# A change to a kernel

A Trainium2 kernel in raw Bass. Each change is traced through the code before it is run; then its result is given, and at the end why.

## The inputs

From the reference program:

~~~python
kernel_name = 'mk_cond_resid_d4_seqx_r2_8e0f27'
~~~

The reference program's inputs, by name, type and shape:

~~~text
x: float32 [4, 1024, 512]
cond_1024: float32 [4, 512]
L0_cond_Wx: float32 [512, 512]
L0_cond_Wh: float32 [512, 512]
L0_cond_b: float32 [512]
L1_cond_conv_b: float32 [512]
L1_cond_Wp: float32 [512, 128]
L1_cond_bp: float32 [128]
L1_cond_Ws: float32 [512, 64]
L1_cond_bs: float32 [64]
L1_cond_A_log: float32 [64]
L1_cond_dt_log: float32 [64]
L1_cond_Wo: float32 [64, 512]
L1_cond_bo: float32 [512]
L2_cond_Wx: float32 [512, 2048]
L2_cond_Wh: float32 [512, 2048]
L2_cond_b: float32 [2048]
L3_cond_base_layer: float32 [512, 512]
L3_cond_w1: float32 [512, 512]
L3_cond_b1: float32 [512]
L3_cond_w2: float32 [512, 8192]
L3_cond_b2: float32 [8192]
L3_cond_ln_g: float32 [512]
L3_cond_ln_b: float32 [512]
~~~

## The kernel

This version passes the check below. Parts that the changes do not touch are left out, as marked.

~~~python
import numpy as np
import concourse.bass as bass
from concourse import mybir
from contextlib import ExitStack
F32 = mybir.dt.float32
F16 = mybir.dt.float16
U32 = mybir.dt.uint32
ALU = mybir.AluOpType
ACT = mybir.ActivationFunctionType
AX = mybir.AxisListType
RMAX = bass.bass_isa.ReduceOp.max
P = 128
NB, T, D = 4, 1024, 512
CT = 32
NCH = T // CT
TOK = NB * CT
KB = D // P
QC = 32
NQ = P // QC
G = 4
GB = G * KB
NS = 64
TAPS = 4
RANK = 8
LN_EPS = 1e-5
H_SCALE = 4096.0
R_SCALE = 8192.0
NH = 2
HB = KB // NH
HG = G * HB
HW = HG * QC
RW = KB * QC
LO = 16
XS = 2 * LO
PIECES = [(0, 14), (14, 24), (24, 30), (30, 32)]
W2C = 512
W2R = 2 * D * RANK // W2C
WQ = W2C // NQ
DP = WQ // RANK
W2BUFS = 4
VROWS = 56
XT_STEP = 0
OUT_STEPS = [1, 2, 6, 13]
CONV_STEPS = [0, 1, 2, 2]
SSM_STEP = 3
HOLD_STEPS = [11, 30, 31]
L0_STEP = 7
RECIP_STEP = 7
RECIP_CUTS = [0, 40, 88, TOK]
SCAN_STEP = 11
WO_STEP = 12
ARRIVE_STEP = 20
L2_STEP = 14
L2_MM = 4
L2_ALL = GB * KB
W1_STEP = 1
GELU_STEP = 2
W2_STEP = 4
LMAX_STEP = 2
LMAX_W = 1024
LMAX_N = KB * G * D // LMAX_W
LSCALE_STEP = LMAX_STEP + LMAX_N
LSPLIT_STEP = LSCALE_STEP + 3
H0_STEPS = [LSPLIT_STEP + G * (k + 1) for k in range(KB)]
SSM_PREP_STEP = H0_STEPS[-1] + 1
LAYER_STEP = H0_STEPS[-1] + 5
def l2_last_step(g):
    return L2_STEP + (KB * KB * (g + 1) - 1) // L2_MM
def chunk_work(i):
    return dict(rnn=0 <= i < NCH, l0=i >= 0 and i + 1 < NCH, l0_after=i >= 0 and i + 2 < NCH, mid=1 <= i <= NCH,
                lstm=2 <= i <= NCH + 1, out=3 <= i <= NCH + 2)
FIRST_FULL, LAST_FULL = 4, NCH - 3
assert (LAST_FULL + 1 - FIRST_FULL) % 2 == 0
HEAD = list(range(0, FIRST_FULL))
TAIL = list(range(LAST_FULL + 1, NCH + 3))
def resid_stack_kernel(nc, x, cond, l0_Wx, l0_Wh, l0_b, conv_b, Wp, bp, Ws, bs, A_log, dt_log, Wo, bo,
                       l2_Wx, l2_Wh, l2_b, base, w1, b1, w2, b2, ln_g, ln_b, out):
    ctx = ExitStack()
    with ctx:
        def sb(name, shape, dt=F32):
            return ctx.enter_context(nc.sbuf_tensor(name, shape, dt))
        def pb(name):
            return ctx.enter_context(nc.psum_tensor(name, [P, 512], F32))
        def sem(name):
            return ctx.enter_context(nc.semaphore(name))
        stage = sb("stage", [P, 3 * 2048])
        def reuse(at):
            return stage[:, at * KB * TOK:(at + 1) * KB * TOK]
        whl = sb("lstm_Wh_parts", [P, KB, NH, 2, NQ, HW], F16)
        whr = sb("rnn_Wh_parts", [P, KB, 2, NQ, RW], F16)
        wxl = sb("lstm_Wx", [P, KB, G * D])
        wxr = sb("rnn_Wx", [P, KB, D])
        wp = sb("ssm_Wp", [P, KB, 2 * NS])
        ws = sb("ssm_Ws", [P, KB, NS])
        wo = sb("ssm_Wo", [NS, D])
        layer = sb("layer_plus_2I", [P, NB, KB, D])
        vrow = sb("vector_rows", [VROWS, P])
        nrow = sb("state_rows", [5, NS])
        b2r = sb("b2_rows", [W2R * NQ, WQ])
        vecT = sb("vectors", [P, VROWS])
        nvec = sb("state_vectors", [NS, 5])
        condT = vecT[:, 0:KB * NB].rearrange("p (n k) -> p k n", k=KB)
# ... lines 103 to 113 left out
        ident = sb("ident", [P, P])
# ... lines 115 to 121 left out
        lmax = sb("lstm_max_pieces", [P, LMAX_N])
        def hidden(v):
            return v.rearrange("p (b t n) -> p b t n", b=KB, t=CT)
        HALO = TAPS - 1
        xrow = sb("x_rows", [P, D])
# ... lines 127 to 153 left out
        states = st_.rearrange("p (t n) -> p t n", n=NB)
        st0 = sb("state0", [NS, NB])
        spw = sb("softplus_work", [NS, 8, 2])
        whl32 = layer[:, :, :, :].rearrange("p n k d -> p (n k d)").rearrange("p (k n) -> p k n", k=KB)
        w2s = [wxl[:, (q + 1) % W2BUFS, :].rearrange("p (k n) -> p k n", k=KB) for q in range(W2BUFS)]
        whr32 = wxl[:, 0, :].rearrange("p (k n) -> p k n", k=KB)
        xl_flat = [t[:, :, :, :].rearrange("p t g n -> p (t g n)") for t in xl]
        w1s = xl_flat[1].rearrange("p (k n) -> p k n", k=KB)
        xw = xl_flat[0].rearrange("p (e r a d) -> p e r a d", e=2, r=RANK, d=DP)
        xab = sb("x_a", [RANK, NB, D])
        xbb = xl_flat[1][0:RANK, :].rearrange("p (n d) -> p n d", n=NB)
        baseI = layer[:, NB - 1, :, :]
        crow, lnc, lnq = [t[0:NB, :, :, :].rearrange("p b t n -> p (b t n)") for t in (x2, x2s[0], x3s[0])]
        stat = sb("ln_stat", [NB, 8])
        aeT = sb("aeT", [P, KB, QC])
        hmT = sb("hmT", [P, KB, QC])
        hm_arg = sb("hm_arg", [P, KB, QC])
        psL0, psL1, psR, psOut, psX, psS, psA, psB = [pb(n) for n in
            ("ps_lstm0", "ps_lstm1", "ps_rnn", "ps_out", "ps_x", "ps_ssm", "ps_lstm_in_a", "ps_lstm_in_b")]
        psL = (psL0, psL1)
        psI = psA
        d_rnnw, d_rnnx, d_x0, d_rows, d_crow, d_lstmw, d_w1, d_wx, d_ssm, d_xab, d_base = [sem(n) for n in
            ("d_rnnw", "d_rnnx", "d_x0", "d_rows", "d_crow", "d_lstmw", "d_w1", "d_wx", "d_ssm", "d_xab", "d_base")]
        d_w2 = [sem(f"d_w2_{q}") for q in range(W2BUFS)]
        q_id, q_vec, q_cleared = [sem(n) for n in ("q_id", "vec_chain", "cleared")]
        (rows_mm, x0_mm, x0_t, xr0_mm, rmax, rmax_all, r_scaled, r_hi, r_split, rnn_h0_mm, ln_var, ln_std, ln_rows, ln_mm, ln_t,
         w1_mm, hm_t, hm_ready, w2_mm, xw_ready, lmax_s, lmax_all, l_scaled, l_src, l_hi0, l_split, lstm_h0_mm, ab_exp,
         ssm_consts, layer_mm, layer_ready) = [sem(n) for n in (
            "rows_mm", "x0_mm", "x0_ready", "xr0_mm", "rnn_max", "rnn_max_all", "rnn_scaled", "rnn_hi", "rnn_split", "rnn_h0_mm",
            "ln_var", "ln_std", "ln_rows", "ln_mm", "ln_ready", "w1_mm", "hm_arg_ready", "hm_ready", "w2_mm", "xw_ready", "lstm_max",
            "lstm_max_all", "lstm_scaled", "lstm_src", "lstm_hi0", "lstm_split", "lstm_h0_mm", "ab_exp", "ssm_consts",
            "layer_mm", "layer_ready")]
        arrive = sem("engines_arrived")
        x_arrived = sem("x_arrived")
# ... lines 188 to 200 left out
        block = ctx.enter_context(nc.Block())
        def rows(w):
            return w.rearrange("(k p) n -> p k n", p=P)
        def pipeline(eng, body):
            for i in HEAD:
                body(i, i % 2, i, chunk_work(i), chunk_work(i - 1))
            with nc.Fori(FIRST_FULL, LAST_FULL, 2, engines=[eng.engine], hint_back_edge=True) as i:
                for h in range(2):
                    body(i + h, (FIRST_FULL + h) % 2, None, chunk_work(FIRST_FULL + h), chunk_work(FIRST_FULL + 1))
            for i in TAIL:
                body(i, i % 2, i, chunk_work(i), chunk_work(i - 1))
        def next_chunk(eng, name):
            eng.wait_ge(go[name], 1)
            eng.sem_clear(go[name])
        @block.sync
        def _(sp):
            x_v = x.rearrange("n (i t) d -> i n t d", t=CT)
            out_v = out.rearrange("n (i t) d -> i n t d", t=CT)
            w2v = w2.rearrange("(k p) (q n) -> q p k n", p=P, n=W2C)
            def load_w2(q):
                sp.dma_start(w2s[q % W2BUFS], w2v[q]).then_inc(d_w2[q % W2BUFS], 16)
            sp.dma_start(whr32, rows(l0_Wh)).then_inc(d_rnnw, 16)
            sp.dma_start(xrow[:, :], x_v[0]).then_inc(d_x0, 16)
            sp.dma_start(wxr[:, :, :], rows(l0_Wx)).then_inc(d_rnnx, 16)
            sp.dma_start(whl32, rows(l2_Wh)).then_inc(d_lstmw, 16)
            sp.dma_start(w1s, rows(w1)).then_inc(d_w1, 16)
            for q in range(W2BUFS - 1):
                load_w2(q)
            sp.dma_start(b2r[:, :], b2.rearrange("(r n) -> r n", n=WQ)).then_inc(d_ssm, 16)
            sp.dma_start(wp[:, :, :], rows(Wp)).then_inc(d_ssm, 16)
            sp.dma_start(ws[:, :, :], rows(Ws)).then_inc(d_ssm, 16)
            sp.dma_start(wo[:, :], Wo[:, :]).then_inc(d_ssm, 16)
            def body(i, par, known, w, _p):
                S = sets[par]
                if w["l0_after"]:
                    sp.wait_ge(S["xT_mm"], 1)
                    sp.dma_start(xrow[:, :], x_v[i + 2]).then_inc(S["next_x_arrived"], 16)
                if known == 0:
                    sp.wait_ge(r_split, KB)
                    sp.wait_ge(rnn_h0_mm, 1)
                    for q in range(W2BUFS - 1, W2R):
                        if q >= W2BUFS:
                            sp.wait_ge(w2_mm, q - W2BUFS + 1)
                        load_w2(q)
                    sp.wait_ge(w2_mm, W2R)
                    sp.dma_start(wxl[:, :, :], rows(l2_Wx)).then_inc(d_wx, 16)
                    sp.wait_ge(w1_mm, 1)
                    sp.wait_ge(xw_ready, W2R)
                    for e, dst in ((0, xab[:, :, :]), (1, xbb)):
                        for q in range(NQ):
                            for n in range(NB):
                                sp.dma_start(dst[:, n, :].rearrange("r (a q d) -> r a q d", q=NQ, d=DP)[:, :, q, :],
                                             xw[QC * q + n:QC * q + n + 1, e, :, :, :]).then_inc(d_xab, 16)
                if known == 1:
                    sp.wait_ge(l_split, KB * G)
                    sp.wait_ge(lstm_h0_mm, KB)
                    sp.dma_start(baseI, rows(base)).then_inc(d_base, 16)
                if w["out"]:
                    sp.wait_ge(S["out_ready"], 1)
                    for n in range(NB):
                        sp.dma_start(out_v[i - 3, n], orow[CT * n:CT * (n + 1), :]).then_inc(S["out_stored"], 16)
                    sp.wait_ge(S["out_stored"], 16 * NB)
                sp.wait_ge(arrive, 4)
                sp.sem_clear(set_range[1 - par])
                sp.sem_clear(arrive)
                for e in go.values():
                    sp.sem_inc(e, 1)
            sp.wait_ge(x0_mm, 1)
            sp.dma_start(xrow[:, :], x_v[1]).then_inc(x_arrived, 16)
            pipeline(sp, body)
        @block.gpsimd
        def _(pool):
            nc.gpsimd.memset(ident[:, :], 0.0).then_inc(q_id, 1)
            pool.wait_ge(q_id, 1)
            nc.gpsimd.affine_select(out=ident[:, :], in_=ident[:, :], compare_op=ALU.not_equal, fill=1.0, base=0,
# ... lines 276 to 278 left out
            def body(_i, par, known, w, p):
                S, S_last = sets[par], sets[1 - par]
                n = [0]
                def step(ins):
                    n[0] += 1
                    ins.then_inc(S["pool_done"], 1)
                    pool.wait_ge(S["pool_done"], n[0])
                Q = nc.gpsimd
                def fill(s):
                    for h in range(NH):
                        if s >= 2:
                            pool.wait_ge(S[f"lstm_summed{h}"], s - 1)
                        elif p["lstm"]:
                            pool.wait_ge(S_last[f"lstm_summed{h}"], CT - 1 + s)
                        Q.tensor_copy(tr[h][s % 2][:, :, XS:XS + NB],
                                      xl[par][:, s, h * HG:(h + 1) * HG, :]).then_inc(S[f"lstm_in_ready{h}"], 1)
                def fill_rnn(s):
                    if s >= 2:
                        pool.wait_ge(S["rnn_summed"], s - 1)
                    else:
                        if p["rnn"]:
                            pool.wait_ge(S_last["rnn_summed"], CT - 1 + s)
                        if s == 0 and p["l0"]:
                            pool.wait_ge(S_last["l0_ready"], KB)
                        if s == 0 and known == 0:
                            pool.wait_ge(x0_t, 1 + KB)
                    Q.tensor_copy(tr_r[s % 2][:, :, XS:XS + NB], xr[par][:, :, s, :]).then_inc(S["rnn_x_filled"], 1)
                def convolve(b):
                    pool.wait_ge(S["tap_ready"], TAPS * (b + 1))
                    for k in range(1, TAPS):
                        ins = Q.tensor_tensor(conv[:, b, :, :], conv[:, b, :, :], taps[k - 1][:, b, :, :], ALU.add)
                        if k < TAPS - 1:
                            step(ins)
                    ins.then_inc(S["conv_ready"], 1)
                def series(c, last=False):
                    step(Q.tensor_scalar(pol_b, pol_a, c, None, ALU.add))
                    step(Q.tensor_tensor(pol_a, pol_b, sr if last else qr, ALU.mult))
                def residuals(a, z, par=par, w=w, S=S):
                    ts = slice(a, z)
                    if w["rnn"]:
                        pool.wait_ge(S["rnn_tanh"], z)
                        Q.tensor_tensor(x1T[par][:, :, HALO + a:HALO + z, :], xT[par][:, :, ts, :], hr[:, :, ts, :], ALU.add
                                        ).then_inc(S["x1_ready"], 1)
                    if w["lstm"]:
                        for h in range(NH):
                            pool.wait_ge(S[f"lstm_h_ready{h}"], z)
                        Q.tensor_tensor(x3s[par][:, :, ts, :], x2s[par][:, :, ts, :], hl[:, :, ts, :], ALU.add
                                        ).then_inc(S["x3_ready"], 1)
# ... lines 327 to 386 left out
        def _(act):
# ... lines 388 to 395 left out
            act.dma_start(vrow[48:52, :], row(ln_g, P)).then_inc(d_rows, 16)
            act.dma_start(vrow[52:56, :], row(ln_b, P)).then_inc(d_rows, 16)
            act.dma_start(nrow[0:2, :], row(bp, NS)).then_inc(d_rows, 16)
            act.dma_start(nrow[2:3, :], row(bs, NS)).then_inc(d_rows, 16)
            act.dma_start(nrow[3:4, :], row(A_log, NS)).then_inc(d_rows, 16)
            act.dma_start(nrow[4:5, :], row(dt_log, NS)).then_inc(d_rows, 16)
            act.wait_ge(ln_var, 1)
            nc.scalar.activation(stat[:, 3:4], stat[:, 2:3], ACT.Sqrt).then_inc(ln_std, 1)
            act.wait_ge(x0_mm, 1)
            nc.scalar.activation(xT[0].rearrange("p b t n -> p b n t"),
                                 psX[:, :].rearrange("p (b n t) -> p b n t", b=KB, n=NB), ACT.Identity).then_inc(x0_t, 1)
            act.wait_ge(r_scaled, 1)
            for k in range(KB):
                nc.scalar.activation(whr[:, k, 0, :, :].rearrange("p j (b c) -> p j b c", b=KB),
                                     whr32[:, k, :].rearrange("p (b j c) -> p j b c", b=KB, c=QC),
# ... lines 411 to 419 left out
            A = nc.scalar
            def body(_i, par, known, w, p):
                S, S_last = sets[par], sets[1 - par]
                def hidden_layer():
                    act.wait_ge(hm_t, 1)
                    for m in range(KB):
                        A.activation(hmT[:, m, 0:NB], hm_arg[:, m, 0:NB], ACT.Gelu, bias=b1T[:, m:m + 1]).then_inc(hm_ready, 1)
                def low_rank_rows(q):
                    act.wait_ge(w2_mm, q + 1)
                    A.activation(xw[:, q // (W2R // 2), :, q % (W2R // 2), :],
                                 (psB, psOut)[q % 2][:, 0:WQ].rearrange("p (d r) -> p r d", r=RANK), ACT.Copy).then_inc(xw_ready, 1)
                def lstm_weights(u):
                    k, g = u // G, u % G
                    src = whl32[:, k, g * D:(g + 1) * D]
                    if u == 0:
                        act.wait_ge(l_scaled, 1)
                    A.activation(src, src, ACT.Identity, scale=lgate[:, g // (G - 1):g // (G - 1) + 1]).then_inc(l_src, 1)
                    act.wait_ge(l_src, u + 1)
                    A.activation(whl[:, k, 0, 0, :, g * HB * QC:(g + 1) * HB * QC].rearrange("p j (b c) -> p j b c", b=HB),
                                 src.rearrange("p (h b j c) -> p h j b c", h=NH, b=HB, j=NQ)[:, 0], ACT.Copy).then_inc(l_hi0, 1)
                def gates(h, s):
                    act.wait_ge(S[f"lstm_summed{h}"], s + 1)
                    A.activation(gate[h][:, 0:G, :].rearrange("p g q -> p (g q)"), arg[h][:, :, :].rearrange("p g n -> p (g n)"),
                                 ACT.Tanh, scale=gate_scale).then_inc(S[f"lstm_gated{h}"], 1)
                def tanh_cell(h, s):
                    act.wait_ge(S[f"lstm_cell{h}"], s + 1)
                    A.activation(tc[h][:, :], cell[h], ACT.Tanh, scale=0.5).then_inc(S[f"lstm_tanhc{h}"], 1)
                def conv_taps(a, z):
                    for u in range(a, z):
                        b, k = u // TAPS, u % TAPS
                        A.activation(conv[:, b, :, :] if k == 0 else taps[k - 1][:, b, :, :], x1T[1 - par][:, b, k:k + CT, :],
                                     ACT.Identity, scale=condT[:, b, k:k + 1],
                                     bias=b_conv[:, b:b + 1] if k == 0 else 0.0).then_inc(S["tap_ready"], 1)
                for s in range(CT):
# ... lines 454 to 465 left out
                    if known == 0:
                        if s == GELU_STEP:
                            hidden_layer()
                        if W2_STEP <= s < W2_STEP + W2R:
                            low_rank_rows(s - W2_STEP)
                        if LSPLIT_STEP <= s < LSPLIT_STEP + KB * G:
                            lstm_weights(s - LSPLIT_STEP)
                        if s == SSM_PREP_STEP:
                            A.activation(spw[:, 0, :], ab, ACT.Abs).then_inc(ab_exp, 1)
                            act.wait_ge(ab_exp, 1)
                            A.activation(spw[:, 1, :], spw[:, 0, :], ACT.Exp, scale=-1.0).then_inc(ab_exp, 1)
# ... lines 477 to 529 left out
        def _(vec):
            n = [0]
            def prep(ins, wait=True):
                n[0] += 1
                ins.then_inc(q_vec, 1)
                if wait:
                    vec.wait_ge(q_vec, n[0])
            V = nc.vector
            CLEAR = [hrs[:, :, :], hls[:, :, :], cell[0], cell[1], st0[:, :], x1T[0][:, :, :, :], psL0[:, :], psL1[:, :], psR[:, :],
# ... lines 539 to 552 left out
            def scales(e, hs):
                prep(V.tensor_scalar(wpow[:, e:e + 1], wmaxa[:, e:e + 1], 1e-18, None, ALU.max))
                prep(V.tensor_scalar(wpow[:, e:e + 1].bitcast(U32), wpow[:, e:e + 1].bitcast(U32), 0x7F800000, None, ALU.bitwise_and))
                prep(V.tensor_scalar(wscale[:, e:e + 1].bitcast(U32), wpow[:, e:e + 1].bitcast(U32), 0x7F800000, None, ALU.bitwise_xor))
                prep(V.tensor_scalar(wscale[:, e:e + 1], wscale[:, e:e + 1], 4096.0, None, ALU.mult), wait=False)
                prep(V.tensor_scalar(unscale[:, e:e + 1], wpow[:, e:e + 1], 0.5 / 4096.0 / hs, None, ALU.mult))
# ... lines 559 to 583 left out
            def prepare(r):
                if r == W1_STEP:
                    vec.wait_ge(w1_mm, 1)
                    V.transpose(hm_arg[:, :, :], psB[:, 0:RW].rearrange("p (g c) -> p g c", c=QC)).then_inc(hm_t, 1)
                if LMAX_STEP <= r < LMAX_STEP + LMAX_N:
                    u = r - LMAX_STEP
                    if u == 0:
                        vec.wait_ge(d_lstmw, 16)
                    prep(V.tensor_reduce(lmax[:, u:u + 1], whl32.rearrange("p k n -> p (k n)")[:, LMAX_W * u:LMAX_W * (u + 1)],
                                         AX.X, ALU.max, apply_absolute_value=True), wait=(u == LMAX_N - 1))
                    if u == LMAX_N - 1:
                        V.tensor_reduce(wmax[:, 1:2], lmax[:, :], AX.X, ALU.max).then_inc(lmax_s, 1)
                if r == LSCALE_STEP + 1:
                    vec.wait_ge(lmax_all, 1)
                    scales(1, H_SCALE)
                if r == LSCALE_STEP + 2:
                    prep(V.tensor_scalar(lgate[:, 0:1], wscale[:, 1:2], 0.25, None, ALU.mult), wait=False)
                    V.tensor_scalar(lgate[:, 1:2], wscale[:, 1:2], 0.5, None, ALU.mult).then_inc(l_scaled, 1)
                    vec.wait_ge(l_scaled, 1)
                    prep(V.tensor_scalar(xscale[:, 1:2], wscale[:, 1:2], H_SCALE, None, ALU.mult), wait=False)
                    prep(V.tensor_scalar(xscale[:, 0:1], wscale[:, 1:2], 0.5 * H_SCALE, None, ALU.mult))
                    for g in range(G):
                        prep(V.tensor_scalar(b_lsc[:, :, g, :], b_lstm[:, g * KB:(g + 1) * KB].rearrange("p (h b) -> p h b", h=NH),
                                             xscale[:, g // (G - 1):g // (G - 1) + 1], None, ALU.mult), wait=(g == G - 1))
                if LSPLIT_STEP <= r < LSPLIT_STEP + KB * G:
                    u = r - LSPLIT_STEP
                    k, g = u // G, u % G
                    s4 = whl32[:, k, g * D:(g + 1) * D].rearrange("p (h b j c) -> p h j b c", h=NH, b=HB, j=NQ)
                    hi0, lo0, hi1, lo1 = [whl[:, k, h, e, :, g * HB * QC:(g + 1) * HB * QC].rearrange("p j (b c) -> p j b c", b=HB)
                                          for h in range(NH) for e in range(2)]
                    vec.wait_ge(l_src, u + 1)
                    prep(V.tensor_copy(hi1, s4[:, 1]))
                    V.tensor_tensor(lo1, s4[:, 1], hi1, ALU.subtract)
                    vec.wait_ge(l_hi0, u + 1)
                    V.tensor_tensor(lo0, s4[:, 0], hi0, ALU.subtract).then_inc(l_split, 1)
                if r == SSM_PREP_STEP:
                    prep(V.tensor_scalar(spw[:, 2, :], ab, 0.0, None, ALU.max))
                    vec.wait_ge(ab_exp, 2)
                    softplus(V, prep, spw[:, 2, :], spw[:, 1, :], spw[:, 3, :], spw[:, 3, :], spw[:, 4, :], spw[:, 5, :],
                             spw[:, 6, :], spw[:, 7, :], spt[:, :])
                    prep(V.tensor_tensor(decay1[:, :], spt[:, 0:1], spt[:, 1:2], ALU.mult))
                    prep(V.tensor_scalar(decay1[:, :], decay1[:, :], -1.0, 1.0, ALU.mult, ALU.add))
                    prep(V.memset(decay[:, :], 1.0))
                    V.tensor_scalar(decay[:, :], decay[:, :], decay1[:, :], None, ALU.mult).then_inc(ssm_consts, 1)
                if r == LAYER_STEP:
                    vec.wait_ge(d_base, 16)
                    vec.wait_ge(q_id, 2)
                    for b in range(KB):
                        d = baseI[:, b, P * b:P * (b + 1)]
                        prep(V.scalar_tensor_tensor(out=d, in0=ident[:, :], scalar=2.0, in1=d, op0=ALU.mult, op1=ALU.add), wait=(b == KB - 1))
                if LAYER_STEP < r <= LAYER_STEP + NB * KB:
                    u = r - LAYER_STEP - 1
                    vec.wait_ge(layer_mm, u + 1)
                    V.tensor_tensor(layer[:, u // KB, u % KB, :], (psOut, psB)[u % 2][:, :], baseI[:, u % KB, :], ALU.add
                                    ).then_inc(layer_ready, 1)
# ... lines 639 to 641 left out
                def mark(ins):
                    n[0] += 1
                    ins.then_inc(S["vec_done"], 1)
                    return n[0]
                def half(t, h):
                    return t[:, h * HB:(h + 1) * HB]
                def transpose(h, s):
                    if known == 2 and s == 0:
                        vec.wait_ge(lstm_h0_mm, KB)
                    vec.wait_ge(S[f"lstm_mm{h}"], s + 1)
                    return mark(V.transpose(tr[h][s % 2][:, :, 0:QC], psL[h][:, 0:HW].rearrange("p (g c) -> p g c", c=QC)))
                def reduce(h, s, at):
                    vec.wait_ge(S[f"lstm_in_ready{h}"], s + 1)
                    vec.wait_ge(S["vec_done"], at)
                    three = tr[h][s % 2][:, :, :].rearrange("p g (s n) -> p g s n", n=NB)[:, :, 0:XS // NB + 1:LO // NB, :]
                    V.tensor_reduce(arg[h][:, :, :], three.rearrange("p g s n -> p g n s"), AX.X, ALU.add
                                    ).then_inc(S[f"lstm_summed{h}"], 1)
                def products(h, s):
                    vec.wait_ge(S[f"lstm_gated{h}"], s + 1)
                    return mark(V.scalar_tensor_tensor(out=prod[h][:, :, :], in0=gate[h][:, 0:2, :], scalar=1.0,
                                                       in1=gate[h][:, G - 1:G + 1, :], op0=ALU.add, op1=ALU.mult))
                def new_cell(h, at):
                    vec.wait_ge(S["vec_done"], at)
                    V.scalar_tensor_tensor(out=cell[h], in0=prod[h][:, 1, :], scalar=0.5, in1=prod[h][:, 0, :],
                                           op0=ALU.mult, op1=ALU.add).then_inc(S[f"lstm_cell{h}"], 1)
                def out_gate(h):
                    return mark(V.tensor_scalar(o_s[h][:, :], gate[h][:, 2, :], 1.0, H_SCALE, ALU.add, ALU.mult))
                def new_h(h, s, o_at):
                    vec.wait_ge(S[f"lstm_tanhc{h}"], s + 1)
                    vec.wait_ge(S["vec_done"], o_at)
                    o3 = o_s[h][:, :].rearrange("p (b n) -> p b n", b=HB)
                    t3 = tc[h][:, :].rearrange("p (b n) -> p b n", b=HB)
                    at = mark(V.tensor_tensor(half(hl, h)[:, :, s, :], o3, t3, ALU.mult))
                    return at, o3, t3
                def hi_part(h, o3, t3):
                    return mark(V.tensor_tensor(half(hls, h)[:, :, 0:NB], o3, t3, ALU.mult))
                def lo_part(h, s, at):
                    vec.wait_ge(S["vec_done"], at)
                    V.tensor_tensor(half(hls, h)[:, :, LO:LO + NB], half(hl, h)[:, :, s, :], half(hls, h)[:, :, 0:NB], ALU.subtract
                                    ).then_inc(S[f"lstm_h_ready{h}"], 1)
# ... lines 682 to 696 left out
                def transpose_rnn(s):
                    if known == 0 and s == 0:
                        vec.wait_ge(rnn_h0_mm, 1)
                    vec.wait_ge(S["rnn_mm"], s + 1)
                    return mark(V.transpose(tr_r[s % 2][:, :, 0:QC], psR[:, 0:RW].rearrange("p (g c) -> p g c", c=QC)))
                def reduce_rnn(s, at):
                    vec.wait_ge(S["rnn_x_filled"], s + 1)
                    vec.wait_ge(S["vec_done"], at)
                    three = tr_r[s % 2][:, :, :].rearrange("p g (s n) -> p g s n", n=NB)[:, :, 0:XS // NB + 1:LO // NB, :]
                    V.tensor_reduce(arg_r[:, :, :], three.rearrange("p g s n -> p g n s"), AX.X, ALU.add).then_inc(S["rnn_summed"], 1)
# ... lines 707 to 750 left out
        @block.tensor
        def _(pe):
            mm = nc.tensor.matmul
            pe.wait_ge(q_id, 2)
            pe.wait_ge(d_x0, 16)
            for b in range(KB):
                last = x_transpose(mm, xrow, psX, ident, b)
            last.then_inc(x0_mm, 1)
            pe.wait_ge(d_rows, 16 * 12)
            mm(psS[:, 0:VROWS], vrow[:, :], ident[0:VROWS, 0:VROWS], start=True, stop=True).then_inc(rows_mm, 1)
            mm(psS[0:NS, VROWS:VROWS + 5], nrow[:, :], ident[0:5, 0:5], start=True, stop=True).then_inc(rows_mm, 1)
            pe.wait_ge(x0_t, 1)
            pe.wait_ge(d_rnnx, 16)
            for m in range(KB):
                for k in range(KB):
# ... lines 766 to 769 left out
            for k in range(KB):
                last = mm(psS[:, 64 + NB * k:64 + NB * (k + 1)], lnc[:, P * k:P * (k + 1)], ident[0:NB, 0:NB], start=True, stop=True)
            last.then_inc(ln_mm, 1)
            def prepare(r):
                if r == W1_STEP:
                    pe.wait_ge(d_w1, 16)
                    pe.wait_ge(ln_t, KB)
                    pe.wait_ge(x0_t, 1 + KB)
                    for k in range(KB):
                        for j in range(NQ):
                            last = mm(psB[QC * j:QC * (j + 1), 0:RW], aeT[:, k, :], w1s[:, k, :].rearrange("p (b j c) -> p j b c", j=NQ, c=QC)[:, j],
                                      start=(k == 0), stop=(k == KB - 1), tile_position=(0, QC * j))
                    last.then_inc(w1_mm, 1)
                if W2_STEP <= r < W2_STEP + W2R:
                    q = r - W2_STEP
                    if q == 0:
                        pe.wait_ge(hm_ready, KB)
                        pe.wait_ge(d_ssm, 16 * 4)
                    if q >= 2:
                        pe.wait_ge(xw_ready, q - 1)
                    pe.wait_ge(d_w2[q % W2BUFS], 16 * (q // W2BUFS + 1))
                    out_ = (psB, psOut)[q % 2]
                    for k in range(KB):
                        for c in range(NQ):
                            mm(out_[QC * c:QC * (c + 1), 0:WQ], hmT[:, k, :], w2s[q % W2BUFS][:, k, WQ * c:WQ * (c + 1)],
                               start=(k == 0), stop=False, tile_position=(0, QC * c))
                    for c in range(NQ):
                        pick = ident[0:W2R * NQ, q * NQ + c:q * NQ + c + 1].to_broadcast([W2R * NQ, QC])
                        last = mm(out_[QC * c:QC * (c + 1), 0:WQ], pick, b2r[:, :], start=False, stop=True, tile_position=(0, QC * c))
                    last.then_inc(w2_mm, 1)
                if r in H0_STEPS:
                    k = H0_STEPS.index(r)
                    pe.wait_ge(l_src, G * (k + 1))
                    w5 = whl32[:, k, :].rearrange("p (g h b j c) -> p h j g b c", g=G, h=NH, b=HB, j=NQ)
                    for h in range(NH):
                        for j in range(NQ):
                            last = mm(psL[h][QC * j:QC * j + LO + NB, 0:HW], cond_l[:, k, :], w5[:, h, j],
                                      start=(k == 0), stop=(k == KB - 1), tile_position=(0, QC * j))
                    last.then_inc(lstm_h0_mm, 1)
                if LAYER_STEP <= r < LAYER_STEP + NB * KB:
                    u = r - LAYER_STEP
                    if u == 0:
                        pe.wait_ge(d_xab, 16 * 2 * NQ * NB)
                    if u >= 2:
                        pe.wait_ge(layer_ready, u - 1)
                    w_ = xab[:, u // KB, P * (u % KB):P * (u % KB + 1)]
                    mm((psOut, psB)[u % 2][:, :], w_, xbb[:, u // KB, :], start=True, stop=True).then_inc(layer_mm, 1)
            def body(_i, par, known, w, p):
                S, S_last = sets[par], sets[1 - par]
                for s in range(CT):
# ... lines 820 to 825 left out
                        def products(h, k, parts=(0, 1)):
                            for e in parts:
                                for j in range(NQ):
                                    ins = mm(psL[h][QC * j:QC * j + LO + NB, 0:HW], hls[:, k, :], whl[:, k, h, e, j, :],
                                             start=(k == 0 and e == 0), stop=(k == KB - 1 and e == 1), tile_position=(0, QC * j))
                            return ins
# ... lines 832 to 890 left out
                    if w["mid"] and SSM_STEP <= s < SSM_STEP + 3:
                        c = (2, 0, 1)[s - SSM_STEP]
                        if c == 2:
                            if known == 1:
                                pe.wait_ge(d_ssm, 16 * 4)
                            pe.wait_ge(S_last["x1_ready"], len(PIECES))
                        if c == 0:
                            pe.wait_ge(S["conv_ready"], KB)
# ... lines 899 to 912 left out
                        if s == L0_STEP + KB - 1:
                            last.then_inc(S["l0_mm"], 1)
                    if s in HOLD_STEPS:
                        for _ in range(3):
                            mm(psS[:, 3 * TOK:4 * TOK], ident[:, :], ident[:, :], start=True, stop=True)
                    if w["mid"] and s == WO_STEP:
                        pe.wait_ge(S["y_ready"], 1)
                        for b in range(KB):
# ... lines 921 to 945 left out
def x_transpose(mm, xrow, psX, ident, b):
    w_ = xrow[:, P * b:P * (b + 1)]
    return mm(psX[:, TOK * b:TOK * (b + 1)], w_, ident[:, :], start=True, stop=True)
def rnn_in(mm, wxr, xT, psI, m, k):
    w_ = wxr[:, k, P * m:P * (m + 1)]
    return mm(psI[:, TOK * m:TOK * (m + 1)], w_, xT[:, k, :, :].rearrange("p t n -> p (t n)"),
              start=(k == 0), stop=(k == KB - 1))
# ... lines 953 to 958 left out
    link(V.scalar_tensor_tensor(out=pb_, in0=pa, scalar=1.0 / 13, in1=q, op0=ALU.add, op1=ALU.mult))
    link(V.scalar_tensor_tensor(out=pa, in0=pb_, scalar=1.0 / 11, in1=q, op0=ALU.add, op1=ALU.mult))
    link(V.scalar_tensor_tensor(out=pb_, in0=pa, scalar=1.0 / 9, in1=q, op0=ALU.add, op1=ALU.mult))
    link(V.scalar_tensor_tensor(out=pa, in0=pb_, scalar=1.0 / 7, in1=q, op0=ALU.add, op1=ALU.mult))
    link(V.scalar_tensor_tensor(out=pb_, in0=pa, scalar=1.0 / 5, in1=q, op0=ALU.add, op1=ALU.mult))
    link(V.scalar_tensor_tensor(out=pa, in0=pb_, scalar=1.0 / 3, in1=q, op0=ALU.add, op1=ALU.mult))
    link(V.scalar_tensor_tensor(out=pb_, in0=pa, scalar=1.0, in1=s, op0=ALU.add, op1=ALU.mult))
    link(V.scalar_tensor_tensor(out=out, in0=pb_, scalar=2.0, in1=zmax, op0=ALU.mult, op1=ALU.add))
N_CLEAR = 13
_INS = ['x', 'cond_1024', 'L0_cond_Wx', 'L0_cond_Wh', 'L0_cond_b', 'L1_cond_conv_b', 'L1_cond_Wp', 'L1_cond_bp',
# ... lines 969 to 971 left out
def kernel(**inputs):
# ... lines 973 to 976 left out
    for name in _INS:
        a = np.ascontiguousarray(inputs[name])
        arrays[f"in_{name}"] = a
        args.append(nc.dram_tensor(f"in_{name}", a.shape, mybir.dt.from_np(a.dtype), kind="ExternalInput").ap())
    out = nc.dram_tensor("out_0", (NB, T, D), F32, kind="ExternalOutput").ap()
# ... lines 982 to 985 left out
~~~

## The check

Each version is built for the chip and then run in the instruction-level simulator with its race detector on. The run must end, and the outputs must be finite and agree with the reference within bounds. A version can fail by a data race, a semaphore race, a deadlock, NaN or inf, wrong values, a read of memory that it has not written, or a refusal by the build. The simulator fills memory that was never written with NaN and refuses most reads of bytes that still belong to an earlier tile.

## Change 1, to the kernel above

~~~diff
--- before.py
+++ after.py
@@ -33,11 +33,12 @@
 LO = 16
 XS = 2 * LO
 PIECES = [(0, 14), (14, 24), (24, 30), (30, 32)]
-W2C = 512
-W2R = 2 * D * RANK // W2C
+W2C = 2048
+W2G = 2 * D * RANK // W2C
+W2N = W2G * KB
 WQ = W2C // NQ
 DP = WQ // RANK
-W2BUFS = 4
+W2BUFS = 3
 VROWS = 56
 XT_STEP = 0
 OUT_STEPS = [1, 2, 6, 13]
@@ -55,7 +56,7 @@
 L2_ALL = GB * KB
 W1_STEP = 1
 GELU_STEP = 2
-W2_STEP = 4
+W2_STEPS = [5 + -(-5 * q // 4) for q in range(W2N)]
 LMAX_STEP = 2
 LMAX_W = 1024
 LMAX_N = KB * G * D // LMAX_W
@@ -63,7 +64,8 @@
 LSPLIT_STEP = LSCALE_STEP + 3
 H0_STEPS = [LSPLIT_STEP + G * (k + 1) for k in range(KB)]
 SSM_PREP_STEP = H0_STEPS[-1] + 1
-LAYER_STEP = H0_STEPS[-1] + 5
+LAYER_STEP = W2_STEPS[-1] + 7
+FIRST_HOLD = 6
 def l2_last_step(g):
     return L2_STEP + (KB * KB * (g + 1) - 1) // L2_MM
 def chunk_work(i):
@@ -96,7 +98,7 @@
         layer = sb("layer_plus_2I", [P, NB, KB, D])
         vrow = sb("vector_rows", [VROWS, P])
         nrow = sb("state_rows", [5, NS])
-        b2r = sb("b2_rows", [W2R * NQ, WQ])
+        b2r = sb("b2_rows", [W2G * NQ, WQ])
         vecT = sb("vectors", [P, VROWS])
         nvec = sb("state_vectors", [NS, 5])
         condT = vecT[:, 0:KB * NB].rearrange("p (n k) -> p k n", k=KB)
@@ -154,11 +156,11 @@
         states = st_.rearrange("p (t n) -> p t n", n=NB)
         st0 = sb("state0", [NS, NB])
         spw = sb("softplus_work", [NS, 8, 2])
-        whl32 = layer[:, :, :, :].rearrange("p n k d -> p (n k d)").rearrange("p (k n) -> p k n", k=KB)
-        w2s = [wxl[:, (q + 1) % W2BUFS, :].rearrange("p (k n) -> p k n", k=KB) for q in range(W2BUFS)]
-        whr32 = wxl[:, 0, :].rearrange("p (k n) -> p k n", k=KB)
+        whl32 = wxl
         xl_flat = [t[:, :, :, :].rearrange("p t g n -> p (t g n)") for t in xl]
         w1s = xl_flat[1].rearrange("p (k n) -> p k n", k=KB)
+        w2s = [layer[:, q, :, :].rearrange("p k d -> p (k d)") for q in range(W2BUFS)]
+        whr32 = layer[:, W2BUFS - 1, :, :]
         xw = xl_flat[0].rearrange("p (e r a d) -> p e r a d", e=2, r=RANK, d=DP)
         xab = sb("x_a", [RANK, NB, D])
         xbb = xl_flat[1][0:RANK, :].rearrange("p (n d) -> p n d", n=NB)
@@ -172,16 +174,16 @@
             ("ps_lstm0", "ps_lstm1", "ps_rnn", "ps_out", "ps_x", "ps_ssm", "ps_lstm_in_a", "ps_lstm_in_b")]
         psL = (psL0, psL1)
         psI = psA
-        d_rnnw, d_rnnx, d_x0, d_rows, d_crow, d_lstmw, d_w1, d_wx, d_ssm, d_xab, d_base = [sem(n) for n in
-            ("d_rnnw", "d_rnnx", "d_x0", "d_rows", "d_crow", "d_lstmw", "d_w1", "d_wx", "d_ssm", "d_xab", "d_base")]
+        d_rnnw, d_rnnx, d_x0, d_rows, d_crow, d_lstmw, d_w1, d_wx, d_ssm, d_xab, d_base, d_b2 = [sem(n) for n in
+            ("d_rnnw", "d_rnnx", "d_x0", "d_rows", "d_crow", "d_lstmw", "d_w1", "d_wx", "d_ssm", "d_xab", "d_base", "d_b2")]
         d_w2 = [sem(f"d_w2_{q}") for q in range(W2BUFS)]
         q_id, q_vec, q_cleared = [sem(n) for n in ("q_id", "vec_chain", "cleared")]
         (rows_mm, x0_mm, x0_t, xr0_mm, rmax, rmax_all, r_scaled, r_hi, r_split, rnn_h0_mm, ln_var, ln_std, ln_rows, ln_mm, ln_t,
-         w1_mm, hm_t, hm_ready, w2_mm, xw_ready, lmax_s, lmax_all, l_scaled, l_src, l_hi0, l_split, lstm_h0_mm, ab_exp,
+         w1_mm, hm_t, hm_ready, w2_mm, xw_ready, lmax_s, lmax_all, l_scaled, l_src, l_hi, l_split, lstm_h0_mm, ab_exp,
          ssm_consts, layer_mm, layer_ready) = [sem(n) for n in (
             "rows_mm", "x0_mm", "x0_ready", "xr0_mm", "rnn_max", "rnn_max_all", "rnn_scaled", "rnn_hi", "rnn_split", "rnn_h0_mm",
             "ln_var", "ln_std", "ln_rows", "ln_mm", "ln_ready", "w1_mm", "hm_arg_ready", "hm_ready", "w2_mm", "xw_ready", "lstm_max",
-            "lstm_max_all", "lstm_scaled", "lstm_src", "lstm_hi0", "lstm_split", "lstm_h0_mm", "ab_exp", "ssm_consts",
+            "lstm_max_all", "lstm_scaled", "lstm_src", "lstm_hi", "lstm_split", "lstm_h0_mm", "ab_exp", "ssm_consts",
             "layer_mm", "layer_ready")]
         arrive = sem("engines_arrived")
         x_arrived = sem("x_arrived")
@@ -204,7 +206,7 @@
         def pipeline(eng, body):
             for i in HEAD:
                 body(i, i % 2, i, chunk_work(i), chunk_work(i - 1))
-            with nc.Fori(FIRST_FULL, LAST_FULL, 2, engines=[eng.engine], hint_back_edge=True) as i:
+            with nc.Fori(FIRST_FULL, LAST_FULL, 2, engines=[eng.engine], hint_back_edge=True, head_slot={eng.engine: 0}) as i:
                 for h in range(2):
                     body(i + h, (FIRST_FULL + h) % 2, None, chunk_work(FIRST_FULL + h), chunk_work(FIRST_FULL + 1))
             for i in TAIL:
@@ -216,20 +218,17 @@
         def _(sp):
             x_v = x.rearrange("n (i t) d -> i n t d", t=CT)
             out_v = out.rearrange("n (i t) d -> i n t d", t=CT)
-            w2v = w2.rearrange("(k p) (q n) -> q p k n", p=P, n=W2C)
             def load_w2(q):
-                sp.dma_start(w2s[q % W2BUFS], w2v[q]).then_inc(d_w2[q % W2BUFS], 16)
+                g, k = q // KB, q % KB
+                sp.dma_start(w2s[q % W2BUFS], w2[P * k:P * (k + 1), W2C * g:W2C * (g + 1)]).then_inc(d_w2[q % W2BUFS], 16)
+            sp.dma_start(xrow[:, :], x_v[0]).then_inc(d_x0, 16)
             sp.dma_start(whr32, rows(l0_Wh)).then_inc(d_rnnw, 16)
-            sp.dma_start(xrow[:, :], x_v[0]).then_inc(d_x0, 16)
             sp.dma_start(wxr[:, :, :], rows(l0_Wx)).then_inc(d_rnnx, 16)
-            sp.dma_start(whl32, rows(l2_Wh)).then_inc(d_lstmw, 16)
+            sp.wait_ge(d_rows, 16 * 12)
             sp.dma_start(w1s, rows(w1)).then_inc(d_w1, 16)
+            sp.dma_start(whl32[:, :, :], rows(l2_Wh)).then_inc(d_lstmw, 16)
             for q in range(W2BUFS - 1):
                 load_w2(q)
-            sp.dma_start(b2r[:, :], b2.rearrange("(r n) -> r n", n=WQ)).then_inc(d_ssm, 16)
-            sp.dma_start(wp[:, :, :], rows(Wp)).then_inc(d_ssm, 16)
-            sp.dma_start(ws[:, :, :], rows(Ws)).then_inc(d_ssm, 16)
-            sp.dma_start(wo[:, :], Wo[:, :]).then_inc(d_ssm, 16)
             def body(i, par, known, w, _p):
                 S = sets[par]
                 if w["l0_after"]:
@@ -238,23 +237,24 @@
                 if known == 0:
                     sp.wait_ge(r_split, KB)
                     sp.wait_ge(rnn_h0_mm, 1)
-                    for q in range(W2BUFS - 1, W2R):
+                    for q in range(W2BUFS - 1, W2N):
                         if q >= W2BUFS:
                             sp.wait_ge(w2_mm, q - W2BUFS + 1)
                         load_w2(q)
-                    sp.wait_ge(w2_mm, W2R)
-                    sp.dma_start(wxl[:, :, :], rows(l2_Wx)).then_inc(d_wx, 16)
+                    sp.dma_start(baseI, rows(base)).then_inc(d_base, 16)
+                    sp.dma_start(wp[:, :, :], rows(Wp)).then_inc(d_ssm, 16)
+                    sp.dma_start(ws[:, :, :], rows(Ws)).then_inc(d_ssm, 16)
+                    sp.dma_start(wo[:, :], Wo[:, :]).then_inc(d_ssm, 16)
                     sp.wait_ge(w1_mm, 1)
-                    sp.wait_ge(xw_ready, W2R)
                     for e, dst in ((0, xab[:, :, :]), (1, xbb)):
+                        sp.wait_ge(xw_ready, W2G // 2 * (e + 1))
                         for q in range(NQ):
                             for n in range(NB):
                                 sp.dma_start(dst[:, n, :].rearrange("r (a q d) -> r a q d", q=NQ, d=DP)[:, :, q, :],
                                              xw[QC * q + n:QC * q + n + 1, e, :, :, :]).then_inc(d_xab, 16)
-                if known == 1:
-                    sp.wait_ge(l_split, KB * G)
+                    sp.wait_ge(l_split, NH * KB * G)
                     sp.wait_ge(lstm_h0_mm, KB)
-                    sp.dma_start(baseI, rows(base)).then_inc(d_base, 16)
+                    sp.dma_start(wxl[:, :, :], rows(l2_Wx)).then_inc(d_wx, 16)
                 if w["out"]:
                     sp.wait_ge(S["out_ready"], 1)
                     for n in range(NB):
@@ -265,8 +265,6 @@
                 sp.sem_clear(arrive)
                 for e in go.values():
                     sp.sem_inc(e, 1)
-            sp.wait_ge(x0_mm, 1)
-            sp.dma_start(xrow[:, :], x_v[1]).then_inc(x_arrived, 16)
             pipeline(sp, body)
         @block.gpsimd
         def _(pool):
@@ -399,11 +397,14 @@
             act.dma_start(nrow[2:3, :], row(bs, NS)).then_inc(d_rows, 16)
             act.dma_start(nrow[3:4, :], row(A_log, NS)).then_inc(d_rows, 16)
             act.dma_start(nrow[4:5, :], row(dt_log, NS)).then_inc(d_rows, 16)
+            act.dma_start(b2r[:, :], row(b2, WQ)).then_inc(d_b2, 16)
             act.wait_ge(ln_var, 1)
             nc.scalar.activation(stat[:, 3:4], stat[:, 2:3], ACT.Sqrt).then_inc(ln_std, 1)
             act.wait_ge(x0_mm, 1)
             nc.scalar.activation(xT[0].rearrange("p b t n -> p b n t"),
                                  psX[:, :].rearrange("p (b n t) -> p b n t", b=KB, n=NB), ACT.Identity).then_inc(x0_t, 1)
+            act.dma_start(xrow[:, :], x.rearrange("n (i t) d -> i n t d", t=CT)[1]).then_inc(x_arrived, 16)
+            nc.scalar.activation(stat[:, 6:7], stat[:, 2:3], ACT.Tanh).then_inc(ln_std, 1)
             act.wait_ge(r_scaled, 1)
             for k in range(KB):
                 nc.scalar.activation(whr[:, k, 0, :, :].rearrange("p j (b c) -> p j b c", b=KB),
@@ -424,10 +425,10 @@
                     act.wait_ge(hm_t, 1)
                     for m in range(KB):
                         A.activation(hmT[:, m, 0:NB], hm_arg[:, m, 0:NB], ACT.Gelu, bias=b1T[:, m:m + 1]).then_inc(hm_ready, 1)
-                def low_rank_rows(q):
-                    act.wait_ge(w2_mm, q + 1)
-                    A.activation(xw[:, q // (W2R // 2), :, q % (W2R // 2), :],
-                                 (psB, psOut)[q % 2][:, 0:WQ].rearrange("p (d r) -> p r d", r=RANK), ACT.Copy).then_inc(xw_ready, 1)
+                def low_rank_rows(g):
+                    act.wait_ge(w2_mm, KB * (g + 1))
+                    A.activation(xw[:, g // (W2G // 2), :, g % (W2G // 2), :],
+                                 (psB, psOut)[g % 2][:, 0:WQ].rearrange("p (d r) -> p r d", r=RANK), ACT.Copy).then_inc(xw_ready, 1)
                 def lstm_weights(u):
                     k, g = u // G, u % G
                     src = whl32[:, k, g * D:(g + 1) * D]
@@ -435,8 +436,9 @@
                         act.wait_ge(l_scaled, 1)
                     A.activation(src, src, ACT.Identity, scale=lgate[:, g // (G - 1):g // (G - 1) + 1]).then_inc(l_src, 1)
                     act.wait_ge(l_src, u + 1)
-                    A.activation(whl[:, k, 0, 0, :, g * HB * QC:(g + 1) * HB * QC].rearrange("p j (b c) -> p j b c", b=HB),
-                                 src.rearrange("p (h b j c) -> p h j b c", h=NH, b=HB, j=NQ)[:, 0], ACT.Copy).then_inc(l_hi0, 1)
+                    for h in range(NH):
+                        A.activation(whl[:, k, h, 0, :, g * HB * QC:(g + 1) * HB * QC].rearrange("p j (b c) -> p j b c", b=HB),
+                                     src.rearrange("p (h b j c) -> p h j b c", h=NH, b=HB, j=NQ)[:, h], ACT.Copy).then_inc(l_hi, 1)
                 def gates(h, s):
                     act.wait_ge(S[f"lstm_summed{h}"], s + 1)
                     A.activation(gate[h][:, 0:G, :].rearrange("p g q -> p (g q)"), arg[h][:, :, :].rearrange("p g n -> p (g n)"),
@@ -466,8 +468,8 @@
                     if known == 0:
                         if s == GELU_STEP:
                             hidden_layer()
-                        if W2_STEP <= s < W2_STEP + W2R:
-                            low_rank_rows(s - W2_STEP)
+                        if s in W2_STEPS and W2_STEPS.index(s) % KB == KB - 1:
+                            low_rank_rows(W2_STEPS.index(s) // KB)
                         if LSPLIT_STEP <= s < LSPLIT_STEP + KB * G:
                             lstm_weights(s - LSPLIT_STEP)
                         if s == SSM_PREP_STEP:
@@ -589,7 +591,7 @@
                     u = r - LMAX_STEP
                     if u == 0:
                         vec.wait_ge(d_lstmw, 16)
-                    prep(V.tensor_reduce(lmax[:, u:u + 1], whl32.rearrange("p k n -> p (k n)")[:, LMAX_W * u:LMAX_W * (u + 1)],
+                    prep(V.tensor_reduce(lmax[:, u:u + 1], whl32[:, :, :].rearrange("p k n -> p (k n)")[:, LMAX_W * u:LMAX_W * (u + 1)],
                                          AX.X, ALU.max, apply_absolute_value=True), wait=(u == LMAX_N - 1))
                     if u == LMAX_N - 1:
                         V.tensor_reduce(wmax[:, 1:2], lmax[:, :], AX.X, ALU.max).then_inc(lmax_s, 1)
@@ -611,11 +613,10 @@
                     s4 = whl32[:, k, g * D:(g + 1) * D].rearrange("p (h b j c) -> p h j b c", h=NH, b=HB, j=NQ)
                     hi0, lo0, hi1, lo1 = [whl[:, k, h, e, :, g * HB * QC:(g + 1) * HB * QC].rearrange("p j (b c) -> p j b c", b=HB)
                                           for h in range(NH) for e in range(2)]
-                    vec.wait_ge(l_src, u + 1)
-                    prep(V.tensor_copy(hi1, s4[:, 1]))
-                    V.tensor_tensor(lo1, s4[:, 1], hi1, ALU.subtract)
-                    vec.wait_ge(l_hi0, u + 1)
+                    vec.wait_ge(l_hi, NH * u + 1)
                     V.tensor_tensor(lo0, s4[:, 0], hi0, ALU.subtract).then_inc(l_split, 1)
+                    vec.wait_ge(l_hi, NH * u + 2)
+                    V.tensor_tensor(lo1, s4[:, 1], hi1, ALU.subtract).then_inc(l_split, 1)
                 if r == SSM_PREP_STEP:
                     prep(V.tensor_scalar(spw[:, 2, :], ab, 0.0, None, ALU.max))
                     vec.wait_ge(ab_exp, 2)
@@ -751,7 +752,11 @@
         @block.tensor
         def _(pe):
             mm = nc.tensor.matmul
+            def hold(n, bank=psS):
+                for _ in range(n):
+                    mm(bank[:, 3 * TOK:4 * TOK], ident[:, :], ident[:, :], start=True, stop=True)
             pe.wait_ge(q_id, 2)
+            hold(FIRST_HOLD, psOut)
             pe.wait_ge(d_x0, 16)
             for b in range(KB):
                 last = x_transpose(mm, xrow, psX, ident, b)
@@ -759,6 +764,7 @@
             pe.wait_ge(d_rows, 16 * 12)
             mm(psS[:, 0:VROWS], vrow[:, :], ident[0:VROWS, 0:VROWS], start=True, stop=True).then_inc(rows_mm, 1)
             mm(psS[0:NS, VROWS:VROWS + 5], nrow[:, :], ident[0:5, 0:5], start=True, stop=True).then_inc(rows_mm, 1)
+            hold(FIRST_HOLD, psOut)
             pe.wait_ge(x0_t, 1)
             pe.wait_ge(d_rnnx, 16)
             for m in range(KB):
@@ -770,6 +776,11 @@
             for k in range(KB):
                 last = mm(psS[:, 64 + NB * k:64 + NB * (k + 1)], lnc[:, P * k:P * (k + 1)], ident[0:NB, 0:NB], start=True, stop=True)
             last.then_inc(ln_mm, 1)
+            def light(r):
+                s = r % CT
+                if r < CT:
+                    return r > 0 and s != XT_STEP and r not in W2_STEPS and r not in H0_STEPS and not L0_STEP <= s < L0_STEP + KB
+                return s > SSM_STEP + 8 and s < L2_STEP and s != WO_STEP and r >= LAYER_STEP + NB * KB
             def prepare(r):
                 if r == W1_STEP:
                     pe.wait_ge(d_w1, 16)
@@ -780,22 +791,23 @@
                             last = mm(psB[QC * j:QC * (j + 1), 0:RW], aeT[:, k, :], w1s[:, k, :].rearrange("p (b j c) -> p j b c", j=NQ, c=QC)[:, j],
                                       start=(k == 0), stop=(k == KB - 1), tile_position=(0, QC * j))
                     last.then_inc(w1_mm, 1)
-                if W2_STEP <= r < W2_STEP + W2R:
-                    q = r - W2_STEP
+                if r in W2_STEPS:
+                    q = W2_STEPS.index(r)
+                    g, k = q // KB, q % KB
                     if q == 0:
                         pe.wait_ge(hm_ready, KB)
-                        pe.wait_ge(d_ssm, 16 * 4)
-                    if q >= 2:
-                        pe.wait_ge(xw_ready, q - 1)
+                        pe.wait_ge(d_b2, 16)
+                    if k == 0 and g >= 2:
+                        pe.wait_ge(xw_ready, g - 1)
                     pe.wait_ge(d_w2[q % W2BUFS], 16 * (q // W2BUFS + 1))
-                    out_ = (psB, psOut)[q % 2]
-                    for k in range(KB):
+                    out_ = (psB, psOut)[g % 2]
+                    for c in range(NQ):
+                        last = mm(out_[QC * c:QC * (c + 1), 0:WQ], hmT[:, k, :], w2s[q % W2BUFS][:, WQ * c:WQ * (c + 1)],
+                                  start=(k == 0), stop=False, tile_position=(0, QC * c))
+                    if k == KB - 1:
                         for c in range(NQ):
-                            mm(out_[QC * c:QC * (c + 1), 0:WQ], hmT[:, k, :], w2s[q % W2BUFS][:, k, WQ * c:WQ * (c + 1)],
-                               start=(k == 0), stop=False, tile_position=(0, QC * c))
-                    for c in range(NQ):
-                        pick = ident[0:W2R * NQ, q * NQ + c:q * NQ + c + 1].to_broadcast([W2R * NQ, QC])
-                        last = mm(out_[QC * c:QC * (c + 1), 0:WQ], pick, b2r[:, :], start=False, stop=True, tile_position=(0, QC * c))
+                            pick = ident[0:W2G * NQ, g * NQ + c:g * NQ + c + 1].to_broadcast([W2G * NQ, QC])
+                            last = mm(out_[QC * c:QC * (c + 1), 0:WQ], pick, b2r[:, :], start=False, stop=True, tile_position=(0, QC * c))
                     last.then_inc(w2_mm, 1)
                 if r in H0_STEPS:
                     k = H0_STEPS.index(r)
@@ -810,6 +822,7 @@
                     u = r - LAYER_STEP
                     if u == 0:
                         pe.wait_ge(d_xab, 16 * 2 * NQ * NB)
+                        pe.wait_ge(xw_ready, W2G)
                     if u >= 2:
                         pe.wait_ge(layer_ready, u - 1)
                     w_ = xab[:, u // KB, P * (u % KB):P * (u % KB + 1)]
@@ -892,7 +905,7 @@
                         c = (2, 0, 1)[s - SSM_STEP]
                         if c == 2:
                             if known == 1:
-                                pe.wait_ge(d_ssm, 16 * 4)
+                                pe.wait_ge(d_ssm, 16 * 3)
                             pe.wait_ge(S_last["x1_ready"], len(PIECES))
                         if c == 0:
                             pe.wait_ge(S["conv_ready"], KB)
@@ -913,8 +926,9 @@
                         if s == L0_STEP + KB - 1:
                             last.then_inc(S["l0_mm"], 1)
                     if s in HOLD_STEPS:
-                        for _ in range(3):
-                            mm(psS[:, 3 * TOK:4 * TOK], ident[:, :], ident[:, :], start=True, stop=True)
+                        hold(3)
+                    elif known in (0, 1) and light(CT * known + s):
+                        hold(3)
                     if w["mid"] and s == WO_STEP:
                         pe.wait_ge(S["y_ready"], 1)
                         for b in range(KB):
~~~

### Trace

1. Hunks in order.
- Constants: `W2C` 2048, `W2G` 4, `W2N` 16, `WQ` 512, `DP` 64, `W2BUFS` 3. `W2_STEPS` replaces `W2_STEP`, and `LAYER_STEP` and `FIRST_HOLD` are set.
- `b2r` becomes [16, 512].
- Aliases: `whl32` is `wxl`, `w2s` are `layer[:, 0..2]`, `whr32` is `layer[:, 2]`.
- Semaphores: `d_b2` is new, one `d_w2` goes, `l_hi0` becomes `l_hi`.
- `Fori` gets `head_slot`.
- SP: loads are reordered, the w2 load takes one k block, `baseI`, `wp`, `ws`, `wo` and `wxl` loads move, and the x_v[1] load goes.
- ACT: `b2r` load, x_v[1] load, a Tanh into `stat[:, 6:7]`, `low_rank_rows(g)`, both hi halves.
- DVE: lmax slice, and lo halves behind `l_hi`.
- PE: `hold`, `light`, w2 matmuls spread over 16 steps, an extra `xw_ready` wait, `d_ssm` at 48.

2. Step numbers. `-(-5 * q // 4)` is ceil(5q/4). `W2_STEPS` is 5, 7, 8, 9, 10, 12, 13, 14, 15, 17, 18, 19, 20, 22, 23, 24. `LMAX_N` is 8, so `LSPLIT_STEP` is 13 and `H0_STEPS` is 17, 21, 25, 29. `SSM_PREP_STEP` is 30 and `LAYER_STEP` is 31 (was 34). Layer matmuls run at r = 31..46, which is chunk 0 step 31 through chunk 1 step 14.

3. Shapes. `w2[P*k:P*(k+1), 2048*g:...]` is [128, 2048] and `layer[:, q]` flattens to 4 * 512 = 2048. `xw` has 2048 columns: e=2, r=8, d=64, hence a=2. Group g writes `xw[:, g // 2, :, g % 2, :]` as [128, 8, 64] from 512 PSUM columns viewed (d r). The scatter view `"r (a q d)"` with q=4, d=64 gives a=2. Column 2048g + 512c + 8d + r maps to e = g // 2 and row index 256(g % 2) + 64c + d, which is the intended order. The bias has 16 rows of 512, and `pick` uses ident column 4g + c below 16. A 512-column fp32 output is exactly one bank.

4. Do the w2 slots get overwritten early? Load q waits `w2_mm >= q - 2`. At q=3 that is 1, so matmul q=0 on slot 0 has ended. At q=15 it is 13, covering q=12 on slot 0. PE waits `16 * (q // 3 + 1)`: q=15 waits 96, and slot 0 receives q = 0, 3, 6, 9, 12, 15, six loads. Only one is in flight per slot semaphore. Slot 2 aliases `whr32`; q=2 is loaded only after `r_split` KB and `rnn_h0_mm` 1, and the initial loop loads q = 0 and 1 only. The slots are safe.

5. Can an accumulation group lose its partial sum while it stays open over several steps? Group 0 is in psB at steps 5, 7, 8, 9; group 1 in psOut at 10, 12, 13, 14. Between them chunk 0 writes psA (L0), psR and psS (hold). W1 used psB at r=1, and its reader finishes before `hm_ready` KB, waited at q=0. The psOut holds precede the loop. Each column tile has its own quadrant, so four `start` flags do not clear each other. Group 2 at step 15 waits `xw_ready >= 1`; group 3 at step 20 waits 2. ACT reads at steps 9, 14, 19, 24 after `w2_mm` 4, 8, 12, 16. One increment on the last matmul of each step suffices, since the Trainium skill's TensorE page says matmuls complete in program order.

6. Is `wxl` free when l2_Wx lands? Its readers are now DVE lmax, ACT scaling and hi copies, DVE lo and PE h0. SP waits `l_split >= 32`: two increments per u for 16 units. DVE raises the last after `l_hi >= 32`, so the ACT reads are behind it. `lstm_h0_mm >= 4` covers PE. DVE's lo subtract needs the scaled source; ACT waits `l_src` u+1 before the first hi copy, and DVE waits that copy at 2u+1, then 2u+2. The fp16 output dtype is the same one hi0 already had.

7. The layer build. `baseI` is `layer[:, 3]`, no longer under l2_Wh or any w2 slot, so its load in chunk 0 needs no wait. DVE waits `d_base` at r=31. Writing `layer[:, 0]` at r=32 follows `layer_mm >= 1`, which PE raises after every w2 matmul. PE u=0 into psOut waits `xw_ready` 4 and 512 on `d_xab`: 2 * 4 * 4 DMAs of 16. The e=0 DMAs start at `xw_ready` 2 and read the first half of `xw` while ACT fills the second; e is the outermost column dim, so the bytes are disjoint. `xbb` overwrites w1s after `w1_mm`. In chunk 1 the last psB read moves from step 18 to 15, and the lstm input matmuls into psB start at 18.

8. Deadlock? SP in chunk 0 waits in turn for xT_mm (PE step 0), `r_split`, `rnn_h0_mm`, `w2_mm` up to 13 (PE step 20), `w1_mm` 1 (PE step 1), `xw_ready` 2 and 4 (steps 14 and 24), `l_split` 32 (step 28), h0 4 (step 29) and `arrive` 4. PE at 31 needs `d_xab`, which SP issues before it waits on `l_split`. All the waits on SP point forward. SP's new `d_rows` wait needs 12 ACT loads, the number PE already uses; `b2r` has its own semaphore, PE waits it at 16.

9. xrow. ACT issues x_v[1] after `x0_mm >= 1`, thus after PE's read; SP's old copy of that load and its wait are gone together. The next writer waits xT_mm. The `wp`, `ws` and `wo` loads total 48, matching the changed wait at chunk 1. Any further `d_ssm` wait in left-out lines would be unseen.

10. The Tanh into `stat[:, 6:7]`: it follows the Sqrt on one FIFO queue, so `ln_std >= 1` can only be met first by the Sqrt. Whether DVE uses stat column 6 is in lines left out; this stays unverified.

11. Holds on psS. `hold` writes columns 384..511 and touches the whole bank, so a DVE or ACT read of psS at that time would collide. `light` in chunk 0 adds holds at 1, 2, 3, 4, 6, 16, 26, 27, 28 (11, 30 and 31 held before). The order of hold and those waits within step 1 is partly left out. In chunk 1 only s=13 satisfies the step bounds, and r=45 is below 47, so no extra hold runs beside the SSM reads. The two preamble holds write psOut, which has no printed reader before group 1; four entries of CLEAR are unseen.

12. Build. `whl32` is now a tensor handle, and its printed uses are indexed, including the DMA and the lmax line. `b2r` grows by 1536 bytes a partition; the total cannot be formed. Semaphore count is unchanged. `head_slot` is a builder argument whose effect is not shown.

13. Weighing. No printed line gives a fault; slots, counts and column orders agree. The riskiest new access is the l2_Wh alias on `wxl`, closed by `sp.wait_ge(l_split, NH * KB * G)` with `lstm_h0_mm`. The remaining risk lies in hold writes to psS and psOut, stat column 6, and `head_slot`. A pass is forecast.

Verdict before the run: it passes the check (chance of passing: 79 in 100).

### Result

The version passed the check. It also gave the right result on a Trainium2 chip.

## Why change 1 passed

A near version failed with a data race:

~~~text
PsumBankConflict: PSUM bank conflict (core 0): DVE READ(ps_ssm) and the earlier PE WRITE(ps_ssm) both use PSUM bank 5, partitions 0-31, and nothing orders them: the earlier instruction is PE instruction #18 and engine DVE is only synchronized with PE instructions through #12.
Prior Instruction I-16793 :  PE Matmult out=[dt.float32@ps_ssm_set+384:[[512, 128], [1, 128]]] in=[dt.float32@ident_set:[[128, 128], [1, 128]], dt.float32@ident_set:[[128, 128], [1, 128]]] start_tensor_calc=True stop_tensor_calc=True tile_size=(128, 128) tile_position=(0, 0) 
[cut]
~~~

From that version to this one:

~~~diff
--- before.py
+++ after.py
@@ -753,9 +753,9 @@
         def _(pe):
             mm = nc.tensor.matmul
-            def hold(n):
+            def hold(n, bank=psS):
                 for _ in range(n):
-                    mm(psS[:, 3 * TOK:4 * TOK], ident[:, :], ident[:, :], start=True, stop=True)
+                    mm(bank[:, 3 * TOK:4 * TOK], ident[:, :], ident[:, :], start=True, stop=True)
             pe.wait_ge(q_id, 2)
-            hold(FIRST_HOLD)
+            hold(FIRST_HOLD, psOut)
             pe.wait_ge(d_x0, 16)
             for b in range(KB):
@@ -765,5 +765,5 @@
             mm(psS[:, 0:VROWS], vrow[:, :], ident[0:VROWS, 0:VROWS], start=True, stop=True).then_inc(rows_mm, 1)
             mm(psS[0:NS, VROWS:VROWS + 5], nrow[:, :], ident[0:5, 0:5], start=True, stop=True).then_inc(rows_mm, 1)
-            hold(FIRST_HOLD)
+            hold(FIRST_HOLD, psOut)
             pe.wait_ge(x0_t, 1)
             pe.wait_ge(d_rnnx, 16)
~~~

The easiest break is in the PE preamble, right after the row transposes. Two matmuls write psS and each ends with `.then_inc(rows_mm, 1)`. The next line in the near version was `hold(FIRST_HOLD)`, six matmuls into columns 384 to 511 of psS. A consumer that waits on `rows_mm` is ordered behind the transposes but not behind these holds.

Counting PE matmuls gives 6 holds, 4 x transposes and 2 row matmuls, which is #12, then 6 more holds, ending at #18. The message says the same: DVE is synchronized through #12, the writer is #18, its output is `ps_ssm_set+384`, and both sides use bank 5. The DVE read is likely the copy of the transposed rows out of psS; its line is left out.

The passing version writes `hold(FIRST_HOLD, psOut)`, so these matmuls touch another bank. The first printed reader of psOut is the ACT copy of group 1, behind `act.wait_ge(w2_mm, KB * (g + 1))`, long after them in PE order. The first hold group, #1 to #6, was already covered by the wait through #12.

The deciding rule is that two engines must not use one PSUM bank and quadrant unordered, even at disjoint columns. It is stated by the Trainium skill's PSUM page; the message reports the shared bank 5 and partitions 0-31 with no order between the two accesses.

The trace in hindsight. The forecast was right. Step 11 comes closest to the deciding place: it says a hold "touches the whole bank" and that the preamble holds write psOut. It does not say that a hold placed after `rows_mm` in psS would escape the consumer's wait. Step 13 names the l2_Wh alias on `wxl` as the riskiest access instead; the `l_split` and `lstm_h0_mm` waits do close that one.

Recounted and holding: the 16 w2 steps, `LAYER_STEP` 31, 512 on `d_xab`, 32 on `l_split`, the nine steps of chunk 0 at which `light` adds holds, and 1536 bytes for `b2r`.

Steps 9, 10, 11 and 12 leaned on left-out lines: further `d_ssm` waits, stat column 6, the order inside PE step 1 and `CLEAR`, and the space total and `head_slot`. The simulator pass settles these for the check; the chip run shows only a right result.

To carry over. When filler matmuls are added to keep TensorE busy, check every reader of their PSUM bank: a semaphore raised by an earlier matmul does not cover the filler after it, even where the columns are disjoint.
